# A change to a kernel

A Trainium2 kernel in raw Bass. Each change is traced through the code before it is run; then its result is given, and at the end why.

## The inputs

From the reference program:

~~~python
kernel_name = 'mk_cond_seq_d2_seqx_r4_692fa3'
~~~

The reference program's inputs, by name, type and shape:

~~~text
x: float32 [16, 256, 256]
cond_1024: float32 [16, 256]
mask_BxS_bk1: bool [16, 256]
L0_cond_g1: float32 [256]
L0_cond_g2: float32 [256]
L0_cond_w_qkv: float32 [256, 768]
L0_cond_b_qkv: float32 [768]
L0_cond_w_ao: float32 [256, 256]
L0_cond_b_ao: float32 [256]
L0_cond_w_fc: float32 [256, 2048]
L0_cond_b_fc: float32 [2048]
L0_cond_w_fo: float32 [1024, 256]
L0_cond_b_fo: float32 [256]
L0_cond_w_t1: float32 [256, 512]
L0_cond_b_t1: float32 [512]
L0_cond_w_t2: float32 [256, 1024]
L0_cond_b_t2: float32 [1024]
L1_cond_qkv_w: float32 [768, 256]
L1_cond_qkv_b: float32 [768]
L1_cond_proj_w: float32 [256, 256]
L1_cond_proj_b: float32 [256]
L1_cond_fc1_w: float32 [1024, 256]
L1_cond_fc1_b: float32 [1024]
L1_cond_fc2_w: float32 [256, 1024]
L1_cond_fc2_b: float32 [256]
L1_cond_ada_w: float32 [1536, 256]
L1_cond_ada_b: float32 [1536]
~~~

## The kernel

This version passes the check below. Parts that the changes do not touch are left out, as marked.

~~~python
from contextlib import ExitStack
import numpy as np
import concourse.bass as bass
from concourse import mybir
F32 = mybir.dt.float32
F16 = mybir.dt.float16
U8 = mybir.dt.uint8
ALU = mybir.AluOpType
ACT = mybir.ActivationFunctionType
AX = mybir.AxisListType
P = 128
SEQS, TOK, D, HEADS = 16, 256, 256, 16
HD = D // HEADS
TT = TOK // P
KT = D // P
HID = 4 * D
HT = HID // P
PAIRS = HEADS // 2
ROWS = 64
PARTS = ROWS // HD
MAX_SLOT, MASK_SLOT = 3 * HD, 3 * HD + 2
MAX_UNIT = 64.0
MASK_UNIT = 63232.0
EPS = (float(np.finfo(np.float32).eps), 1e-6)
# ... lines 25 to 43 stand in the diff
        steps += [("hid", HT - 1)]
    else:
        n = HT // 2
        for m in range(n + 2):
# ... lines 48 to 87 stand in the diff
    with ctx:
        def sb(name, shape, dt=F32):
            return ctx.enter_context(nc.sbuf_tensor(name, shape, dt))
# ... lines 91 to 93 left out
        def sem(name):
            if name not in sems:
                sems[name] = ctx.enter_context(nc.semaphore(name))
            return sems[name]
        weights = {}
        chunks = []
        for name, kts, n in (("qkv0", KT, 3 * D), ("ao0", KT, D), ("fc0", KT, 2 * HID), ("fo0", HT, D),
                             ("qkv1", KT, 3 * D), ("ao1", KT, D), ("fc1", KT, HID), ("fo1", HT, D)):
            hi, lo = sb(f"w_{name}_hi", [P, kts, n], F16), sb(f"w_{name}_lo", [P, kts, n], F16)
            weights[name] = (hi, lo)
            src = a[name].rearrange("(k p) n -> p k n", p=P)
            step = max(1, 2048 // n)
# ... lines 106 to 112 stand in the diff
            return 0.5 if chunks[n][0] in ("fo0", "fo1") else 1.0
        def staged(n):
            k, c = chunks[n][2].shape[1:]
            return stage[n % STAGES][:, 0:k * c].rearrange("p (k n) -> p k n", k=k)
        id32, id16 = sb("id32", [P, P]), sb("id16", [P, P], F16)
        consts = sb("consts", [P, 4, TT])
        b_row = sb("b_row", [P, 8 * D])
        b_qkv = (b_row[:, 0:3 * D], b_row[:, 5 * D:8 * D])
# ... lines 121 to 128 left out
        probs = sb("probs", [P, PRING, KT, TOK])
# ... lines 130 to 132 left out
        w_t1 = flat_probs[:, KT * 6 * D:KT * 8 * D].rearrange("p (k n) -> p k n", k=KT)
        w_t2 = [r[:].rearrange("p t c -> p (t c)") for r in (rope_c, rope_s)]
        t1 = sb("t1", [P, 4, SEQS])
        t1_tanh, t1_act = sb("t1_tanh", [P, 2, SEQS]), sb("t1_act", [P, 2, SEQS])
# ... lines 137 to 154 stand in the diff
            rs[s] = sb(f"rs_{s}", [P, 7, TT])
            xn[s] = sb(f"xn_{s}", [P, TT, D])
# ... lines 157 to 176 stand in the diff
        pS = [bank("pS0"), bank("pS1")]
        pX = [bank("pX0"), bank("pX1")]
# ... lines 179 to 184 stand in the diff
            return ap.rearrange("p a b -> p (a b)")
        def over_tiles(ap):
            return ap.unsqueeze(1).to_broadcast([P, TT, ap.shape[-1]])
        class Chain:
            def __init__(self, eng, name, before=0):
                self.eng, self.sem, self.n = eng, sem(name), before
            def link(self, ins):
                ins.then_inc(self.sem, 1)
# ... lines 193 to 200 stand in the diff
            with eng.Fori(2, SEQS - 1) as i:
                for step in iteration(i):
                    do(*step)
            for i in range(SEQS - 1, SEQS + 2):
                for step in iteration(i):
                    do(*step)
        def not_first(s):
            return not (type(s) is int and s == 0)
        def not_last(s):
            return not (type(s) is int and s == SEQS - 1)
# ... lines 211 to 214 left out
        def _(sp):
            sp.dma_start(cond[:], a["cond"].rearrange("(k p) s -> p k s", p=P)).then_inc(sem("cond_in"), 16)
            sp.dma_start(b_col[:], a["b_col"]).then_inc(sem("cols_in"), 16)
            sp.dma_start(w_t1, a["t1"].rearrange("(k p) n -> p k n", p=P)).then_inc(sem("t1_in"), 16)
            for k in range(KT):
                sp.dma_start(w_t2[k], a["t2"][k * P:(k + 1) * P, :]).then_inc(sem("t2_in"), 16)
            sp.dma_start(mask8[:], a["mask"]).then_inc(sem("mask_in"), 16)
            sp.dma_start(gate_b[:], a["gate_b"]).then_inc(sem("gate_b_in"), 16)
            sp.dma_start(w_ada, a["ada"].rearrange("(k p) n -> p k n", p=P)).then_inc(sem("ada_in"), 16)
            sp.dma_start(x0[:], a["x"][0].rearrange("(t p) d -> p t d", p=P)).then_inc(sem("x_in"), 16)
            for n in range(STAGES):
                sp.dma_start(staged(n), chunks[n][1]).then_inc(sem(f"stage{n}_in"), 16)
            sp.dma_start(b_row[:], a["b_row"]).then_inc(sem("rows_in"), 16)
            sp.dma_start(rope[:], a["rope"].rearrange("(t p) c -> p t c", p=P)).then_inc(sem("rope_in"), 16)
            def load_mod(stream, layer, s):
# ... lines 230 to 242 stand in the diff
            sp.dma_start(gates_dram, gates[:]).then_inc(sem("gates_out"), 16)
            sp.wait_ge(sem("mods_out"), 16)
            sp.wait_ge(sem("gates_out"), 16)
# ... lines 246 to 265 stand in the diff
        def _(pool):
            start = Chain(pool, "pool_start")
            start.link(pool.memset(id32[:], 0.0))
            start.link(pool.affine_select(out=id32[:], in_=id32[:], compare_op=ALU.not_equal, fill=1.0, base=0,
# ... lines 270 to 272 left out
            pool.tensor_copy(id16[:], id32[:]).then_inc(sem("ids_made"), 1)
            def rstd(s, layer, seq, job):
# ... lines 275 to 284 left out
                c.link(pool.tensor_tensor(r[:, 4], r[:, 3], r[:, 3], ALU.mult))
                c.link(pool.tensor_tensor(r[:, 5], r[:, 4], r[:, 2], ALU.mult))
                c.link(pool.tensor_tensor(r[:, 4], r[:, 5], consts[:, 0], ALU.mult))
# ... lines 288 to 302 stand in the diff
                    pool.wait_ge(sem("rope_in"), 16)
                for t in range(TT):
# ... lines 305 to 307 left out
                    pool.tensor_tensor(rope_c[:, t].rearrange("p (h c) -> p h c", c=HD), x, cos,
                                       ALU.mult).then_inc(sem("a0_rope"), 1)
                    xp = qk32[:, t].rearrange("p (h i two) -> p h i two", i=HD // 2, two=2)
                    sp_ = rope_s[:, t].rearrange("p (h i two) -> p h i two", i=HD // 2, two=2)
                    for e in range(2):
                        sin = rope[:, t, HD + 8 * e:HD + 8 * e + 8].unsqueeze(1).to_broadcast(
                            [P, 2 * HEADS, HD // 2])
                        pool.tensor_tensor(sp_[:, :, :, e], xp[:, :, :, 1 - e], sin,
                                           ALU.mult).then_inc(sem("a0_rope"), 1)
# ... lines 317 to 326 left out
        def _(act):
# ... lines 328 to 331 left out
            def split_weights(n):
                act.wait_ge(sem(f"stage{n % STAGES}_in"), 16 * (n // STAGES + 1))
                act.activation(chunks[n][2], staged(n), ACT.Copy, scale=halving(n)).then_inc(sem("w_hi"), 1)
            for n in range(last_chunk["ao0"]):
                split_weights(n)
            def modulate(s, layer, seq, job):
                act.wait_ge(sem(f"{s}_turned"), job + 1)
                act.wait_ge(sem(f"mod_{s}{layer}_in"), 16 * (seq + 1))
                m = mod[s, layer]
# ... lines 341 to 368 stand in the diff
                    if h >= PRING:
# ... lines 370 to 383 stand in the diff
                    act.wait_ge(sem("f0_fc"), HT * s + m + 1)
                    if m >= 2:
                        act.wait_ge(sem("f0_hid_lo"), HT * s + m - 1)
                    act.activation(act_work[:, m % 2, 0], pF[m % 2][:, TOK:2 * TOK], ACT.Tanh, scale=0.5,
                                   bias=half_bg[:, m:m + 1]).then_inc(sem("f0_gate"), 1)
                    act.activation(act_work[:, m % 2, 1], pF[m % 2][:, TOK:2 * TOK], ACT.Identity,
                                   bias=b_col[:, HT + m:HT + m + 1]).then_inc(sem("f0_gate"), 1)
                elif stream == "f" and kind == "fc":
# ... lines 392 to 395 left out
                    for j in range(2):
                        act.activation(xs1[:, m % 2, j], pF[m % 2][:, j * TOK:(j + 1) * TOK], ACT.Identity,
                                       bias=b_col[:, 16 + 2 * m + j:17 + 2 * m + j]).then_inc(sem("f1_xs"), 1)
# ... lines 399 to 405 left out
            walk(act, do)
        @block.vector
# ... lines 408 to 417 stand in the diff
            dve.tensor_tensor(cond_silu[:], cond_silu[:], cond[:], ALU.mult).then_inc(sem("cond_silu"), 1)
            dve.wait_ge(sem("cols_in"), 16)
            dve.tensor_scalar(half_bg[:], b_col[:, HT:2 * HT], 0.5, None, ALU.mult).then_inc(sem("half_bg"), 1)
            dve.wait_ge(sem("t1_mm"), 1)
            for m in range(4):
                dve.tensor_scalar(t1[:, m], pS[0][:, m * SEQS:(m + 1) * SEQS], b_col[:, 24 + m:25 + m], None,
                                  ALU.add).then_inc(sem("t1_made"), 1)
# ... lines 425 to 428 left out
            dve.tensor_tensor(t1_act[:], t1_act[:], t1[:, 0:2], ALU.mult).then_inc(sem("t1_act"), 1)
            dve.wait_ge(sem("t2_mm"), 1)
            for m in range(8):
                dve.tensor_scalar(tp[:, m], pS[1][:, m * SEQS:(m + 1) * SEQS], b_col[:, 28 + m:29 + m], None,
                                  ALU.add).then_inc(sem("tp_made"), 1)
            dve.wait_ge(sem("ada_mm"), 1)
            for m in range(12):
                dve.tensor_scalar(ada[:, m], pX[0][:, m * SEQS:(m + 1) * SEQS], b_col[:, 36 + m:37 + m], None,
                                  ALU.add).then_inc(sem("ada_made"), 1)
# ... lines 438 to 440 left out
            for k in range(KT):
                for st in range(2):
# ... lines 443 to 445 left out
                    c.link(dve.tensor_copy(mods[:, :, 4 * st + 2 + k], tp[:, 4 * st + k]))
                    c.link(dve.tensor_scalar(mods[:, :, 8 + 4 * st + k], ada[:, 6 * st + 2 + k], 1.0, None,
                                             ALU.add))
                    c.link(dve.tensor_copy(mods[:, :, 10 + 4 * st + k], ada[:, 6 * st + k]))
            dve.tensor_copy(mods[:, :, 16:18], mask8[:]).then_inc(sem("mods_made"), 1)
            dve.wait_ge(sem("gates_mm"), 1)
            dve.wait_ge(sem("gate_b_in"), 16)
            for st in range(2):
                c.link(dve.tensor_copy(gates[:, 2 * D * st:2 * D * st + D], pX[1][0:SEQS, D * st:D * st + D]))
                ins = dve.tensor_tensor(gates[:, 2 * D * st + D:2 * D * (st + 1)],
                                        gates[:, 2 * D * st:2 * D * st + D],
                                        gate_b[:, D * st:D * st + D], ALU.mult)
                if st == 0:
                    c.link(ins)
                else:
                    ins.then_inc(sem("gates_made"), 1)
            def split_weights(n):
                dve.wait_ge(sem("w_hi"), n + 1)
                dve.scalar_tensor_tensor(out=chunks[n][3], in0=staged(n), scalar=halving(n), in1=chunks[n][2],
                                         op0=ALU.mult, op1=ALU.subtract).then_inc(sem("w_split"), 1)
# ... lines 466 to 468 left out
            def stats(s, layer, seq, job):
                x = source[s, layer]
                if (s, layer) == ("a", 0):
                    dve.wait_ge(sem("x_in"), 16 * (seq + 1))
# ... lines 473 to 479 stand in the diff
                dve.memset(settled[:], 0.0)
                for t in range(TT):
                    dve.bn_aggr(mv[s][:, t], bn6[s][:, t]).then_inc(sem(f"{s}_moments"), 1)
            def norm(s, layer, seq, job):
                dve.wait_ge(sem(f"{s}_moments"), TT * (job + 1))
                dve.wait_ge(sem(f"{s}_rstd"), job + 1)
                for t in range(TT):
                    r = rs[s][:, 6, t:t + 1]
                    if layer == 0:
                        ins = dve.tensor_scalar(xn[s][:, t], source[s, layer][:, t], r, None, ALU.mult)
                    else:
                        ins = dve.tensor_scalar(xn[s][:, t], source[s, layer][:, t], mv[s][:, t, 0:1], r,
                                                ALU.subtract, ALU.mult)
                    ins.then_inc(sem(f"{s}_xn"), 1)
            def split(s, job):
                dve.wait_ge(sem(f"{s}_h32"), KT * (job + 1))
                dve.tensor_copy(hhi[s][:], h32[s][:]).then_inc(sem(f"{s}_hhi"), 1)
# ... lines 497 to 524 stand in the diff
                elif kind == "norm":
                    norm(stream, layer, s, job)
                elif kind == "split":
# ... lines 528 to 534 stand in the diff
                else:
# ... lines 536 to 551 stand in the diff
                            dve.wait_ge(sem("a0_rope"), 3 * TT * s + 3 * (t + 1))
                            ins = dve.tensor_tensor(qkr[:, t], rope_c[:, t], rope_s[:, t], ALU.add)
                        else:
                            dve.wait_ge(sem("a_qk"), TT * job + t + 1)
                            dve.wait_ge(sem("valid_in"), 16 * (s + 1))
# ... lines 557 to 563 stand in the diff
                        dve.memset(qs, 0.0).then_inc(sem("a_slots"), 1)
                        dve.memset(ks, 0.0).then_inc(sem("a_slots"), 1)
                    else:
                        v = valid[:].unsqueeze(2).to_broadcast([P, TT, HEADS])
                        dve.tensor_scalar(qs, v, MASK_UNIT, None, ALU.mult).then_inc(sem("a_slots"), 1)
                        dve.tensor_scalar(ks, v, MASK_UNIT, -MASK_UNIT, ALU.mult, ALU.add).then_inc(
                            sem("a_slots"), 1)
                    for t in range(TT):
                        dve.wait_ge(sem("a_qkr"), TT * job + t + 1)
                        both = []
                        for rows, c0, again, lo in ((q_rows, 0, 2, 1), (k_rows, D, 1, 2)):
# ... lines 575 to 577 left out
                            dve.tensor_copy(part[:, :, 0:again + 1:again],
                                            x.unsqueeze(2).to_broadcast([P, HEADS, 2, HD])).then_inc(
# ... lines 580 to 584 left out
                elif kind == "score":
                    _, t, p = step
# ... lines 587 to 590 left out
                elif kind == "max":
# ... lines 592 to 596 left out
                    dve.tensor_scalar(hi, m, 1 / MAX_UNIT, None, ALU.mult).then_inc(sem("a_max_hi"), 1)
                    dve.wait_ge(sem("a_max_hi"), TT * job + t + 1)
# ... lines 599 to 617 stand in the diff
                if kind != "hid":
                    return
# ... lines 620 to 623 left out
                dve.scalar_tensor_tensor(out=work[:, 0], in0=work[:, 0], scalar=1.0, in1=work[:, 1], op0=ALU.add,
                                         op1=ALU.mult).then_inc(sem("f0_silu"), 1)
                dve.wait_ge(sem("f0_silu"), n)
                dve.scalar_tensor_tensor(out=work[:, 0], in0=pF[m % 2][:, 0:TOK], scalar=b_col[:, m:m + 1],
                                         in1=work[:, 0], op0=ALU.add, op1=ALU.mult).then_inc(sem("f0_hid"), 1)
# ... lines 629 to 655 left out
        def _(pe):
            def small(dst, w, x, n, arrived, signal):
                pe.wait_ge(sem(arrived), 16 * (KT if arrived == "t2_in" else 1))
                for m in range(n):
                    for k in range(KT):
                        ins = pe.matmul(dst[:, m * SEQS:(m + 1) * SEQS], w[k][:, m * P:(m + 1) * P], x[:, k],
                                        start=(k == 0), stop=(k == KT - 1))
                ins.then_inc(sem(signal), 1)
# ... lines 664 to 671 left out
            for st in range(2):
                for k in range(KT):
                    ins = pe.transpose(pX[1][0:SEQS, D * st + P * k:D * st + P * (k + 1)],
                                       ada[:, 6 * st + 4 + k], id32[:])
            ins.then_inc(sem("gates_mm"), 1)
# ... lines 677 to 683 stand in the diff
                        ins = pe.transpose(turned[s][:, k * TOK + t * P:k * TOK + (t + 1) * P],
                                           xn[s][:, t, k * P:(k + 1) * P], id32[:])
                ins.then_inc(sem(f"{s}_turned"), 1)
            def three(dst, terms):
                todo = [(l, r) for lh, ll, rh, rl in terms for l, r in ((lh, rh), (lh, rl), (ll, rh))]
                for n, (l, r) in enumerate(todo):
                    ins = pe.matmul(dst, l, r, start=(n == 0), stop=(n == len(todo) - 1))
                return ins
            def weights_ready(name, s):
                if static_start(s):
                    pe.wait_ge(sem("w_split"), last_chunk[name])
            def by_tokens(dst, hi, lo, w, t, cols, kts=KT):
                wh, wl = weights[w]
                tok = slice(t * P, (t + 1) * P)
                return three(dst, [(hi[:, k, tok], lo[:, k, tok], wh[:, k, cols], wl[:, k, cols])
                                   for k in range(kts)])
            def by_features(dst, s, w, m):
                wh, wl = weights[w]
# ... lines 702 to 708 stand in the diff
                ins.then_inc(sem("a_rows_turned"), 1)
            def do(stream, step, layer, s, job):
                kind = step if type(step) in (str, int) else step[0]
                if stream == "w":
                    return
                if kind == "norm":
                    turn_normed(stream, job)
                elif kind == "qkv":
                    weights_ready(f"qkv{layer}", s)
# ... lines 718 to 741 stand in the diff
                    pe.wait_ge(sem("a_max_slots"), TT * job + t + 1)
                    turn_rows(q_rows, t, 4 + t)
                elif kind == "exp":
# ... lines 745 to 756 stand in the diff
                    g = step[1]
                    pe.wait_ge(sem("a_exp"), HEADS * job + 4 * g + 4)
                    if g == 2:
                        pe.wait_ge(sem("a_oT"), 2 * job + 1)
                    for k in range(KT):
# ... lines 762 to 790 stand in the diff
                    if m == 0:
                        weights_ready(f"fc{layer}", s)
                        pe.wait_ge(sem("f_h"), job + 1)
                    if layer == 0:
# ... lines 795 to 797 left out
                        by_features(pF[m % 2][:, TOK:2 * TOK], "f", "fc0", HT + m).then_inc(sem("f0_fc"), 1)
                    else:
# ... lines 800 to 802 left out
                        by_features(pF[m % 2][:, TOK:2 * TOK], "f", "fc1", 2 * m + 1).then_inc(sem("f1_fc"), 1)
# ... lines 804 to 809 left out
                              HT).then_inc(sem("f_fo"), 1)
# ... lines 811 to 816 left out
def kernel(**inputs):
# ... lines 818 to 820 left out
    def rows(n, *names):
        row = np.concatenate([v[k] for k in names])
        return np.broadcast_to(row, (n, row.size))
    def cols(*names):
# ... lines 825 to 850 left out
~~~

## The check

Each version is built for the chip and then run in the instruction-level simulator with its race detector on. The run must end, and the outputs must be finite and agree with the reference within bounds. A version can fail by a data race, a semaphore race, a deadlock, NaN or inf, wrong values, a read of memory that it has not written, or a refusal by the build. The simulator fills memory that was never written with NaN and refuses most reads of bytes that still belong to an earlier tile.

## Change 1, to the kernel above

~~~diff
--- before.py
+++ after.py
@@ -25,19 +25,25 @@
 SCALE = HD ** -0.5
 GELU_C, GELU_A = float(np.sqrt(2.0 / np.pi)), 0.044715
 PRING = 8
-def attention_steps():
-    steps = ["stats", "norm", "split", "qkv", "rot", "slots", "turn"]
-    for t in range(TT):
-        steps += [("score", t, p) for p in range(PAIRS)] + [("max", t)]
+def spread(steps, begin, end):
+    return [(begin + (end - begin) * n / max(1, len(steps) - 1), s) for n, s in enumerate(steps)]
+def front_steps():
+    steps = [(0.0, "stats"), (0.07, "norm"), (0.12, "split"), (0.16, "qkv"), (0.22, "rot"), (0.27, "slots"),
+             (0.32, "turn")]
+    steps += spread([("score", 0, p) for p in range(PAIRS)] + [("max", 0)], 0.38, 0.67)
+    return steps + spread([("score", 1, p) for p in range(PAIRS)] + [("max", 1)], 0.68, 0.97)
+def back_steps():
+    steps = []
     for h in range(HEADS):
         steps.append(("exp", h))
         if h % 4 == 1 and h > 4:
             steps.append(("values", h // 4 - 1))
         if h == 10:
-            steps.append(("heads", 0))
-    return steps + [("values", 3), ("heads", 1), "on", "on_turn", "proj", "res"]
+            steps.append(("evict", 0))
+    steps = spread(steps + [("values", 3), ("evict", 1)], 0.0, 0.7)
+    return steps + [(0.74, "heads"), (0.78, "on"), (0.83, "on_turn"), (0.9, "proj"), (0.96, "res")]
 def ffn_steps(layer):
-    steps = ["stats", "norm", "split"]
+    steps = []
     if layer == 0:
         for m in range(HT):
             steps += [("fc", m)] + ([("hid", m - 1)] if m else [])
@@ -48,40 +54,29 @@
             steps += [("fc", m)] if m < n else []
             steps += [("arg", m - 1)] if 1 <= m <= n else []
             steps += [("hid", m - 2)] if m >= 2 else []
-    return steps + [("fo", 0), ("fo", 1), "res"]
-def merged(attention, ffn):
-    if not attention or not ffn:
-        return [("a", s) for s in attention] + [("f", s) for s in ffn]
-    out, k = [], 0
-    for n, s in enumerate(attention):
-        out.append(("a", s))
-        while k < len(ffn) and (k + 1) * len(attention) <= (n + 1) * len(ffn):
-            out.append(("f", ffn[k]))
-            k += 1
-    return out + [("f", s) for s in ffn[k:]]
+    steps = [(0.01, "stats"), (0.08, "norm"), (0.13, "split")] + spread(steps, 0.18, 0.84)
+    return steps + [(0.87, ("fo", 0)), (0.93, ("fo", 1)), (0.98, "res")]
 def job0(s):
     return 0 if type(s) is int and s == 0 else s * 2 - 1
 def job1(s):
     return 2 * SEQS - 1 if type(s) is int and s == SEQS - 1 else s * 2 + 2
-def iteration(i, first_weights=()):
+def iteration(u, first_weights=()):
     out = []
-    full = type(i) is not int
-    a0 = full or i < SEQS
-    f1 = full or 2 <= i
-    a1 = full or 1 <= i <= SEQS
-    f0 = full or i < SEQS
-    for slot, (has_a, la, sa, ja, has_f, lf, sf, jf) in enumerate((
-        (a0, 0, i, job0, f1, 1, i - 2, job1),
-        (a1, 1, i - 1, job1, f0, 0, i, job0),
+    for slot, jobs in enumerate((
+        (("b", 1, u - 2), ("a", 0, u), ("f", 0, u - 1)),
+        (("b", 0, u), ("a", 1, u - 1), ("f", 1, u - 2)),
     )):
-        steps = merged(attention_steps() if has_a else [], ffn_steps(lf) if has_f else [])
-        todo = list(first_weights[slot]) if first_weights else []
-        for n, (stream, step) in enumerate(steps):
-            if todo and n % 3 == 1:
-                out.append(("w", todo.pop(0), 0, 0, 0))
-            layer, s, j = (la, sa, ja) if stream == "a" else (lf, sf, jf)
-            out.append((stream, step, layer, s, j(s)))
-        out += [("w", k, 0, 0, 0) for k in todo]
+        placed = []
+        for stream, layer, s in jobs:
+            if type(u) is int and not 0 <= s < SEQS:
+                continue
+            steps = {"a": front_steps, "b": back_steps}[stream]() if stream != "f" else ffn_steps(layer)
+            job = (job1 if layer else job0)(s)
+            placed += [(at, (stream, step, layer, s, job)) for at, step in steps]
+        if first_weights:
+            placed += spread([("w", k, 0, 0, 0) for k in first_weights[slot]], 0.05, 0.9)
+        placed.sort(key=lambda x: x[0])
+        out += [x for _, x in placed]
     return out
 def build(nc, a, out):
     ctx = ExitStack()
@@ -106,7 +101,7 @@
             for k in range(0, kts, step):
                 e = min(k + step, kts)
                 chunks.append((name, src[:, k:e, :], hi[:, k:e, :], lo[:, k:e, :]))
-        STAGES = 3
+        STAGES = 2
         stage = [sb(f"stage{n}", [P, 2048]) for n in range(STAGES)]
         last_chunk = {name: n + 1 for n, (name, *_) in enumerate(chunks)}
         def halving(n):
@@ -137,18 +132,18 @@
         tp = sb("tp", [P, 8, SEQS])
         ada = sb("ada", [P, 12, SEQS])
         mask8, mods = sb("mask8", [P, SEQS, TT], U8), sb("mods", [P, SEQS, 18])
-        gate_b = sb("gate_b", [SEQS, 2 * D])
+        gate_b = sb("gate_bias", [SEQS, 2 * D])
         gates = sb("gates", [SEQS, 4 * D])
         mods_dram = nc.dram_tensor("mods_dram", (SEQS, P, 18), F32, kind="Internal").ap()
         gates_dram = nc.dram_tensor("gates_dram", (SEQS, 4 * D), F32, kind="Internal").ap()
         mod = {("a", 0): sb("mod_a0", [P, 4]), ("a", 1): sb("mod_a1", [P, 4]),
                ("f", 0): sb("mod_f0", [P, 4]), ("f", 1): sb("mod_f1", [P, 4])}
         valid = sb("valid", [P, TT])
-        gate = {"a": sb("gate_a", [P, 2, D]), "f": sb("gate_f", [P, 2, D])}
+        gate = {"b": sb("gate_b", [P, 2, D]), "f": sb("gate_f", [P, 2, D])}
         x0, x1, x2, x3, y = (sb(n, [P, TT, D]) for n in ("x0", "x1", "x2", "x3", "y"))
         source = {("a", 0): x0, ("f", 0): x1, ("a", 1): x2, ("f", 1): x3}
-        target = {("a", 0): x1, ("f", 0): x2, ("a", 1): x3, ("f", 1): y}
-        bn6, mv, rs, xn, h32, hhi, hlo, xb, gated = {}, {}, {}, {}, {}, {}, {}, {}, {}
+        target = {("b", 0): x1, ("f", 0): x2, ("b", 1): x3, ("f", 1): y}
+        bn6, mv, rs, xn, h32, hhi, hlo, xb = {}, {}, {}, {}, {}, {}, {}, {}
         for s in "af":
             bn6[s] = sb(f"bn6_{s}", [P, TT, 6])
             mv[s] = sb(f"mv_{s}", [P, TT, 2])
@@ -157,20 +152,25 @@
             h32[s] = sb(f"h32_{s}", [P, KT, TOK])
             hhi[s] = sb(f"hhi_{s}", [P, KT, TOK], F16)
             hlo[s] = sb(f"hlo_{s}", [P, KT, TOK], F16)
-            xb[s] = sb(f"xb_{s}", [P, TT, D])
-            gated[s] = xn[s]
+        for key in ("b", 0), ("b", 1), ("f", 0):
+            xb[key] = sb(f"xb_{key[0]}{key[1]}", [P, TT, D])
+        xb["f", 1] = xb["f", 0]
         settled = sb("settled", [P, 1])
         qk32 = sb("qk32", [P, TT, 2 * D])
         qkr = rope_c
         q_rows = sb("q_rows", [P, TT, HEADS, ROWS], F16)
         k_rows = sb("k_rows", [P, TT, HEADS, ROWS], F16)
-        qT = sb("qT", [P, PAIRS, TOK], F16)
-        kT = sb("kT", [P, PAIRS, 2, TOK], F16)
-        v_ones = sb("v_ones", [P, TT, HEADS, 2 * HD])
+        qT = [sb("qT", [P, PAIRS, TOK], F16)[:],
+              stage[1][:, 0:1024].bitcast(F16).rearrange("p (r t) -> p r t", r=PAIRS)]
+        kT = [sb("kT", [P, PAIRS, 2, TOK], F16)[:],
+              stage[0][:, :].bitcast(F16).rearrange("p (r e t) -> p r e t", r=PAIRS, e=2)]
+        v_ones = [sb("v_ones", [P, TT, HEADS, 2 * HD])[:],
+                  stage[1][:, 1024:2048].rearrange("p (t h c) -> p t h c", t=TT, h=HEADS)]
         neg_max = sb("neg_max", [P, TT, HEADS])
         oT = sb("oT", [P, 2, 2, TOK])
         den = sb("den", [P, TT, HEADS, 1])
         on = sb("on", [P, TT, D])
+        gated = {"b": on, "f": xn["f"]}
         ohi, olo = sb("ohi", [P, KT, TOK], F16), sb("olo", [P, KT, TOK], F16)
         xs1, act_work = sb("xs1", [P, 2, 2, TOK]), sb("act_work", [P, 2, 2, TOK])
         hid_hi, hid_lo = sb("hid_hi", [P, HT, TOK], F16), sb("hid_lo", [P, HT, TOK], F16)
@@ -179,6 +179,7 @@
         pV, pT = bank("pV"), bank("pT")
         pF = [bank("pF0"), bank("pF1")]
         turned = {"a": pT, "f": pF[0]}
+        rows_bank = [pS[0], pS[1], pT, pS[1], pT, pT]
         def tiles(ap, n=2):
             return ap.rearrange("p (t c) -> p t c", t=n)
         def flat(ap):
@@ -193,8 +194,8 @@
                 self.n = self.n + 1
                 self.eng.wait_ge(self.sem, self.n)
         def walk(eng, do, loop=True):
-            lw = [list(range(last_chunk["ao0"], last_chunk["fo0"])),
-                  list(range(last_chunk["fo0"], len(chunks)))]
+            lw = [list(range(last_chunk["ao0"], last_chunk["fc0"])),
+                  list(range(last_chunk["fc0"], len(chunks))) + ["end"]]
             for i in range(2):
                 for step in iteration(i, lw if i == 0 else ()):
                     do(*step)
@@ -230,13 +231,13 @@
                 col = 8 * layer + (4 if stream == "f" else 0)
                 sp.dma_start(mod[stream, layer][:], mods_dram[s, :, col:col + 4]).then_inc(
                     sem(f"mod_{stream}{layer}_in"), 16)
-                if layer:
-                    c = 0 if stream == "a" else 2 * D
-                    sp.dma_start(gate[stream][:].rearrange("p g d -> p (g d)"),
-                                 gates_dram[s, c:c + 2 * D].partition_broadcast(P)).then_inc(
-                                     sem(f"gate_{stream}_in"), 16)
-                    if stream == "a":
-                        sp.dma_start(valid[:], mods_dram[s, :, 16:18]).then_inc(sem("valid_in"), 16)
+                if (stream, layer) == ("a", 1):
+                    sp.dma_start(valid[:], mods_dram[s, :, 16:18]).then_inc(sem("valid_in"), 16)
+            def load_gate(stream, s):
+                c = 0 if stream == "b" else 2 * D
+                sp.dma_start(gate[stream][:].rearrange("p g d -> p (g d)"),
+                             gates_dram[s, c:c + 2 * D].partition_broadcast(P)).then_inc(
+                                 sem(f"gate_{stream}_in"), 16)
             sp.wait_ge(sem("mods_made"), 1)
             sp.dma_start(mods_dram.rearrange("s p c -> p s c"), mods[:]).then_inc(sem("mods_out"), 16)
             sp.wait_ge(sem("gates_made"), 1)
@@ -246,20 +247,31 @@
             for stream in "af":
                 for layer in range(2):
                     load_mod(stream, layer, 0)
+            load_gate("b", 0)
+            load_gate("f", 0)
             for n in range(STAGES, len(chunks)):
                 sp.wait_ge(sem("w_split"), n - STAGES + 1)
                 sp.dma_start(staged(n), chunks[n][1]).then_inc(sem(f"stage{n % STAGES}_in"), 16)
             def do(stream, step, layer, s, job):
-                if step != "res":
-                    return
-                sp.wait_ge(sem(f"{stream}_done"), job + 1)
-                if (stream, layer) == ("f", 1):
-                    sp.dma_start(out[s].rearrange("(t p) d -> p t d", p=P), y[:]).then_inc(sem("y_out"), 16)
-                if not_last(s):
-                    if (stream, layer) == ("a", 0):
-                        sp.dma_start(x0[:], a["x"][s + 1].rearrange("(t p) d -> p t d", p=P)).then_inc(
-                            sem("x_in"), 16)
-                    load_mod(stream, layer, s + 1)
+                if (stream, step) == ("a", ("max", 1)):
+                    if not_last(s):
+                        sp.wait_ge(sem("a_qT"), 4 * (job + 1))
+                        load_mod("a", layer, s + 1)
+                        if layer == 0:
+                            sp.wait_ge(sem("a0_xb"), s + 1)
+                            sp.dma_start(x0[:], a["x"][s + 1].rearrange("(t p) d -> p t d", p=P)).then_inc(
+                                sem("x_in"), 16)
+                elif step == "res":
+                    if (stream, layer) == ("b", 0) or (stream == "b" and not not_last(s)):
+                        return
+                    sp.wait_ge(sem(f"{stream}_done"), job + 1)
+                    if (stream, layer) == ("f", 1):
+                        sp.dma_start(out[s].rearrange("(t p) d -> p t d", p=P), y[:]).then_inc(sem("y_out"), 16)
+                    if not_last(s):
+                        if stream == "f":
+                            load_mod("f", layer, s + 1)
+                        if layer:
+                            load_gate(stream, s + 1)
             walk(sp, do)
             sp.wait_ge(sem("y_out"), 16 * SEQS)
         @block.gpsimd
@@ -288,15 +300,19 @@
                 c.link(pool.tensor_tensor(r[:, 5], r[:, 4], consts[:, 3], ALU.add))
                 pool.tensor_tensor(r[:, 6], r[:, 3], r[:, 5], ALU.mult).then_inc(sem(f"{s}_rstd"), 1)
             def with_bias(s, layer, seq, job):
-                pool.wait_ge(sem(f"{s}_done"), job)
+                to = "b" if s == "a" else "f"
+                if s == "f":
+                    pool.wait_ge(sem("f_done"), job)
+                elif not_first(seq):
+                    pool.wait_ge(sem("b_done"), (job1 if layer else job0)(seq - 1) + 1)
                 if layer == 0:
                     if static_start(seq):
                         pool.wait_ge(sem("rows_in"), 16)
                     bias = b_ao0 if s == "a" else b_fo0
                 else:
-                    pool.wait_ge(sem(f"gate_{s}_in"), 16 * (seq + 1))
-                    bias = gate[s][:, 1]
-                pool.tensor_tensor(xb[s][:], source[s, layer][:], over_tiles(bias), ALU.add).then_inc(
+                    pool.wait_ge(sem(f"gate_{to}_in"), 16 * (seq + 1))
+                    bias = gate[to][:, 1]
+                pool.tensor_tensor(xb[to, layer][:], source[s, layer][:], over_tiles(bias), ALU.add).then_inc(
                     sem(f"{s}{layer}_xb"), 1)
             def rotate(seq, job):
                 if static_start(seq):
@@ -341,28 +357,33 @@
                 for k in range(KT):
                     act.activation(h32[s][:, k], turned[s][:, k * TOK:(k + 1) * TOK], ACT.Identity,
                                    bias=m[:, 2 + k:3 + k], scale=m[:, k:k + 1]).then_inc(sem(f"{s}_h32"), 1)
-            def keep_turned(job, n):
+            def keep_turned(layer, job, n):
                 act.wait_ge(sem("a_rows_turned"), 6 * job + n + 1)
                 t = n % 2
-                src = (pT, pV)[t][:, :].bitcast(F16).rearrange("p (r c) -> p r c", r=PAIRS)
+                src = rows_bank[n][:, :].bitcast(F16).rearrange("p (r c) -> p r c", r=PAIRS)
                 cols = slice(t * P, (t + 1) * P)
                 if n < 2:
                     for e in range(2):
                         rows = slice(e * ROWS, (e + 1) * ROWS)
-                        act.activation(kT[rows, :, e, cols], src[rows], ACT.Copy).then_inc(sem("a_kT"), 1)
+                        act.activation(kT[layer][rows, :, e, cols], src[rows], ACT.Copy).then_inc(sem("a_kT"), 1)
                 else:
-                    act.activation(qT[:, :, cols], src, ACT.Copy).then_inc(sem("a_qT"), 1)
+                    act.activation(qT[layer][:, :, cols], src, ACT.Copy).then_inc(sem("a_qT"), 1)
             def do(stream, step, layer, s, job):
                 kind = step if type(step) is str or type(step) is int else step[0]
                 if stream == "w":
-                    split_weights(step)
+                    if step != "end":
+                        split_weights(step)
                 elif kind == "norm":
                     modulate(stream, layer, s, job)
                 elif kind == "turn":
+                    if not_first(s):
+                        act.wait_ge(sem("b_done"), (job1 if layer else job0)(s - 1) + 1)
+                    elif layer:
+                        act.wait_ge(sem("stages_over"), 2)
                     for n in range(4):
-                        keep_turned(job, n)
+                        keep_turned(layer, job, n)
                 elif kind == "max":
-                    keep_turned(job, 4 + step[1])
+                    keep_turned(layer, job, 4 + step[1])
                 elif kind == "exp":
                     h = step[1]
                     act.wait_ge(sem("a_scoresT"), HEADS * job + h + 1)
@@ -370,14 +391,14 @@
                         act.wait_ge(sem("a_values"), 4 * job + h // 4 - 1)
                     act.activation(probs[:, h % PRING].rearrange("p k t -> p (k t)"), pX[h % 2][:, :], ACT.Exp,
                                    scale=SCALE).then_inc(sem("a_exp"), 1)
-                elif kind == "heads":
+                elif kind == "evict":
                     g = step[1]
                     act.wait_ge(sem("a_values"), 4 * job + 2 * g + 2)
                     act.activation(oT[:, g].rearrange("p q t -> p (q t)"), pV[:, :], ACT.Copy).then_inc(
                         sem("a_oT"), 1)
                 elif kind == "on_turn":
                     act.wait_ge(sem("a_on_turned"), job + 1)
-                    act.activation(ohi[:].rearrange("p k t -> p (k t)"), pT[:, :], ACT.Copy).then_inc(
+                    act.activation(ohi[:].rearrange("p k t -> p (k t)"), pV[:, :], ACT.Copy).then_inc(
                         sem("a_ohi"), 1)
                 elif stream == "f" and kind == "fc" and layer == 0:
                     m = step[1]
@@ -408,10 +429,10 @@
         def _(dve):
             dve.memset(q_rows[:], 0.0).then_inc(sem("rows_made"), 1)
             dve.memset(k_rows[:], 0.0).then_inc(sem("rows_made"), 1)
-            dve.memset(kT[:], 0.0).then_inc(sem("rows_made"), 1)
+            dve.memset(kT[0], 0.0).then_inc(sem("rows_made"), 1)
             dve.wait_ge(sem("rows_made"), 3)
             dve.memset(k_rows[:, :, :, MAX_SLOT:MAX_SLOT + 2], MAX_UNIT).then_inc(sem("rows_made"), 1)
-            dve.memset(v_ones[:], 1.0).then_inc(sem("ones_made"), 1)
+            dve.memset(v_ones[0], 1.0).then_inc(sem("ones_made"), 1)
             c = Chain(dve, "mod_part")
             dve.wait_ge(sem("cond_tanh"), 1)
             c.link(dve.tensor_scalar(cond_silu[:], cond_tanh[:], 0.5, 0.5, ALU.mult, ALU.add))
@@ -473,7 +494,7 @@
                 elif s == "a":
                     dve.wait_ge(sem("f_done"), job0(seq) + 1)
                 else:
-                    dve.wait_ge(sem("a_done"), (job1 if layer else job0)(seq) + 1)
+                    dve.wait_ge(sem("b_done"), (job1 if layer else job0)(seq) + 1)
                 for t in range(TT):
                     dve.bn_stats(bn6[s][:, t], x[:, t]).then_inc(sem(f"{s}_bn"), 1)
                 dve.wait_ge(sem(f"{s}_bn"), TT * (job + 1))
@@ -497,28 +518,28 @@
                 dve.wait_ge(sem(f"{s}_hhi"), job + 1)
                 dve.tensor_tensor(hlo[s][:], h32[s][:], hhi[s][:], ALU.subtract).then_inc(sem(f"{s}_h"), 1)
             def residual(s, layer, seq, job):
-                bank_ = pV if s == "a" else pF[0]
-                if s == "a":
-                    dve.wait_ge(sem("a_proj"), job + 1)
-                else:
-                    dve.wait_ge(sem("f_fo"), TT * (job + 1))
-                dve.wait_ge(sem(f"{s}{layer}_xb"), seq + 1)
+                dve.wait_ge(sem("a_proj"), job + 1) if s == "b" else dve.wait_ge(sem("f_fo"), TT * (job + 1))
+                dve.wait_ge(sem(f"{'a' if s == 'b' else 'f'}{layer}_xb"), seq + 1)
                 if (s, layer) == ("f", 1):
                     if not_first(seq):
                         dve.wait_ge(sem("y_out"), 16 * seq)
                 elif not_first(seq):
-                    dve.wait_ge(sem({("a", 0): "f0_xb", ("f", 0): "a1_xb", ("a", 1): "f1_xb"}[s, layer]), seq)
-                total = tiles(bank_[:, :])
+                    dve.wait_ge(sem({("b", 0): "f0_xb", ("f", 0): "a1_xb", ("b", 1): "f1_xb"}[s, layer]), seq)
+                total = tiles((pX[0] if s == "b" else pF[0])[:, :])
                 if layer:
                     dve.tensor_tensor(gated[s][:], total, over_tiles(gate[s][:, 0]), ALU.mult).then_inc(
                         sem(f"{s}1_gated"), 1)
                     dve.wait_ge(sem(f"{s}1_gated"), seq + 1)
                     total = gated[s][:]
-                dve.tensor_tensor(target[s, layer][:], total, xb[s][:], ALU.add).then_inc(
+                dve.tensor_tensor(target[s, layer][:], total, xb[s, layer][:], ALU.add).then_inc(
                     sem(f"{s}_done"), 1)
             def do(stream, step, layer, s, job):
                 kind = step if type(step) in (str, int) else step[0]
-                if stream == "w":
+                if step == "end":
+                    dve.wait_ge(sem("w_split"), len(chunks))
+                    dve.memset(kT[1], 0.0).then_inc(sem("stages_over"), 1)
+                    dve.memset(v_ones[1], 1.0).then_inc(sem("stages_over"), 1)
+                elif stream == "w":
                     split_weights(step)
                 elif kind == "stats":
                     stats(stream, layer, s, job)
@@ -528,7 +549,7 @@
                     split(stream, job)
                 elif kind == "res":
                     residual(stream, layer, s, job)
-                elif stream == "a":
+                elif stream in "ab":
                     attention(kind, step, layer, s, job)
                 elif layer == 0:
                     ffn0(kind, step, s)
@@ -536,16 +557,20 @@
                     ffn1(kind, step, s)
             def attention(kind, step, layer, s, job):
                 if kind == "qkv":
-                    if type(s) is int and s == 0:
+                    if not_first(s):
+                        dve.wait_ge(sem("b_done"), (job1 if layer else job0)(s - 1) + 1)
+                    else:
                         dve.wait_ge(sem("ones_made"), 1)
+                        if layer:
+                            dve.wait_ge(sem("stages_over"), 2)
                     for t in range(TT):
                         dve.wait_ge(sem("a_qkv"), TT * job + t + 1)
                         dve.tensor_tensor(qk32[:, t], pS[t][:, :], b_qkv[layer][:, 0:2 * D], ALU.add).then_inc(
                             sem("a_qk"), 1)
-                        dve.tensor_tensor(v_ones[:, t, :, 0:HD],
-                                          pX[t][:, 0:D].rearrange("p (h c) -> p h c", c=HD),
-                                          b_qkv[layer][:, 2 * D:3 * D].rearrange("p (h c) -> p h c", c=HD),
-                                          ALU.add).then_inc(sem("a_v"), 1)
+                    dve.tensor_tensor(v_ones[layer][:, :, :, 0:HD],
+                                      pT[:, :].rearrange("p (t h c) -> p t h c", t=TT, c=HD),
+                                      over_tiles(b_qkv[layer][:, 2 * D:3 * D]).rearrange(
+                                          "p t (h c) -> p t h c", c=HD), ALU.add).then_inc(sem("a_v"), 1)
                 elif kind == "rot":
                     for t in range(TT):
                         if layer == 0:
@@ -557,7 +582,7 @@
                             ins = dve.tensor_scalar(qkr[:, t], qk32[:, t], valid[:, t:t + 1], None, ALU.mult)
                         ins.then_inc(sem("a_qkr"), 1)
                 elif kind == "slots":
-                    dve.wait_ge(sem("a_v"), TT * (job + 1))
+                    dve.wait_ge(sem("a_v"), job + 1)
                     qs, ks = q_rows[:, :, :, MASK_SLOT], k_rows[:, :, :, MASK_SLOT]
                     dve.memset(q_rows[:, :, :, MAX_SLOT:MAX_SLOT + 2], 0.0).then_inc(sem("a_slots"), 1)
                     if layer == 0:
@@ -599,19 +624,19 @@
                     dve.scalar_tensor_tensor(out=lo, in0=m, scalar=1 / MAX_UNIT, in1=hi, op0=ALU.mult,
                                              op1=ALU.subtract).then_inc(sem("a_max_slots"), 1)
                 elif kind == "on":
-                    dve.wait_ge(sem("a_heads"), 2 * job + 2)
+                    dve.wait_ge(sem("a_heads"), job + 1)
                     for t in range(TT):
-                        o = pS[t][:, :].rearrange("p (h c) -> p h c", c=2 * HD)
+                        o = pX[t][:, :].rearrange("p (h c) -> p h c", c=2 * HD)
                         dve.reciprocal(den[:, t], o[:, :, HD:HD + 1]).then_inc(sem("a_den"), 1)
                     for t in range(TT):
-                        o = pS[t][:, :].rearrange("p (h c) -> p h c", c=2 * HD)
+                        o = pX[t][:, :].rearrange("p (h c) -> p h c", c=2 * HD)
                         dve.wait_ge(sem("a_den"), TT * job + t + 1)
                         dve.tensor_tensor(on[:, t].rearrange("p (h c) -> p h c", c=HD), o[:, :, 0:HD],
                                           den[:, t].to_broadcast([P, HEADS, HD]), ALU.mult).then_inc(
                                               sem("a_on"), 1)
                 elif kind == "on_turn":
                     dve.wait_ge(sem("a_ohi"), job + 1)
-                    dve.tensor_tensor(olo[:].rearrange("p k t -> p (k t)"), pT[:, :],
+                    dve.tensor_tensor(olo[:].rearrange("p k t -> p (k t)"), pV[:, :],
                                       ohi[:].rearrange("p k t -> p (k t)"), ALU.subtract).then_inc(
                                           sem("a_o"), 1)
             def ffn0(kind, step, s):
@@ -677,7 +702,7 @@
             pe.wait_ge(sem("gates_made"), 1)
             pe.wait_ge(sem("rows_made"), 4)
             def turn_normed(s, job):
-                pe.wait_ge(sem(f"{s}_done"), job)
+                pe.wait_ge(sem("a_qT"), 4 * job) if s == "a" else pe.wait_ge(sem("f_done"), job)
                 for t in range(TT):
                     pe.wait_ge(sem(f"{s}_xn"), TT * job + t + 1)
                     for k in range(KT):
@@ -702,7 +727,7 @@
                 c = slice(m * P, (m + 1) * P)
                 return three(dst, [(wh[:, k, c], wl[:, k, c], hhi[s][:, k], hlo[s][:, k]) for k in range(KT)])
             def turn_rows(rows, t, n):
-                dst = (pT, pV)[t][:, :].bitcast(F16)
+                dst = rows_bank[n][:, :].bitcast(F16)
                 for p in range(PAIRS):
                     ins = pe.transpose(dst[:, p * P:(p + 1) * P],
                                        rows[:, t, 2 * p:2 * p + 2].rearrange("p h c -> p (h c)"), id16[:])
@@ -718,24 +743,26 @@
                     pe.wait_ge(sem("a_h"), job + 1)
                     for t in range(TT):
                         by_tokens(pS[t][:, :], hhi["a"], hlo["a"], f"qkv{layer}", t, slice(0, 2 * D))
-                        by_tokens(pX[t][:, 0:D], hhi["a"], hlo["a"], f"qkv{layer}", t,
+                        by_tokens(pT[:, t * D:(t + 1) * D], hhi["a"], hlo["a"], f"qkv{layer}", t,
                                   slice(2 * D, 3 * D)).then_inc(sem("a_qkv"), 1)
                 elif kind == "turn":
                     pe.wait_ge(sem("a_slots"), 3 * (job + 1))
                     for t in range(TT):
                         pe.wait_ge(sem("a_rows"), 4 * job + 2 * (t + 1))
                         turn_rows(k_rows, t, t)
-                    for t in range(TT):
-                        pe.wait_ge(sem("a_kT"), 4 * job + 2 * (t + 1))
-                        turn_rows(q_rows, t, 2 + t)
+                    pe.wait_ge(sem("a_v"), job + 1)
+                    turn_rows(q_rows, 0, 2)
+                    pe.wait_ge(sem("a_kT"), 4 * (job + 1))
+                    turn_rows(q_rows, 1, 3)
                 elif kind == "score":
                     _, t, p = step
                     n = t * PAIRS + p
-                    pe.wait_ge(sem("a_qT"), 4 * job + t + 1)
+                    if n == 0:
+                        pe.wait_ge(sem("a_qT"), 4 * job + 2)
                     if n >= 2:
                         pe.wait_ge(sem("a_max"), 16 * job + n - 1)
-                    pe.matmul(pS[p % 2][:, :], qT[:, p, t * P:(t + 1) * P],
-                              kT[:, p].rearrange("p e t -> p (e t)"), start=True, stop=True).then_inc(
+                    pe.matmul(pS[p % 2][:, :], qT[layer][:, p, t * P:(t + 1) * P],
+                              kT[layer][:, p].rearrange("p e t -> p (e t)"), start=True, stop=True).then_inc(
                                   sem("a_scores"), 1)
                 elif kind == "max":
                     t = step[1]
@@ -745,12 +772,13 @@
                     h = step[1]
                     if h == 0:
                         pe.wait_ge(sem("a_qT"), 4 * job + 4)
-                        pe.wait_ge(sem("a_v"), TT * (job + 1))
+                        pe.wait_ge(sem("a_v"), job + 1)
+                        pe.wait_ge(sem("b_done"), job)
                     if h >= 2:
                         pe.wait_ge(sem("a_exp"), HEADS * job + h - 1)
                     for k in range(KT):
                         ins = pe.matmul(pX[h % 2][:, k * TOK:(k + 1) * TOK],
-                                        kT[:, h // 2, h % 2, k * P:(k + 1) * P], qT[:, h // 2],
+                                        kT[layer][:, h // 2, h % 2, k * P:(k + 1) * P], qT[layer][:, h // 2],
                                         start=True, stop=True)
                     ins.then_inc(sem("a_scoresT"), 1)
                 elif kind == "values":
@@ -762,29 +790,30 @@
                         for j in range(4):
                             h = 4 * g + j
                             ins = pe.matmul(pV[32 * j:32 * j + 32, (g % 2) * TOK:(g % 2 + 1) * TOK],
-                                            v_ones[:, k, h], probs[:, h % PRING, k],
+                                            v_ones[layer][:, k, h], probs[:, h % PRING, k],
                                             start=(k == 0), stop=(k == KT - 1))
                     ins.then_inc(sem("a_values"), 1)
                 elif kind == "heads":
-                    g = step[1]
-                    pe.wait_ge(sem("a_oT"), 2 * job + g + 1)
-                    for q in range(2):
-                        for t in range(TT):
-                            c = (2 * g + q) * P
-                            ins = pe.transpose(pS[t][:, c:c + P], oT[:, g, q, t * P:(t + 1) * P], id32[:])
+                    pe.wait_ge(sem("a_exp"), HEADS * (job + 1))
+                    for g in range(2):
+                        pe.wait_ge(sem("a_oT"), 2 * job + g + 1)
+                        for q in range(2):
+                            for t in range(TT):
+                                c = (2 * g + q) * P
+                                ins = pe.transpose(pX[t][:, c:c + P], oT[:, g, q, t * P:(t + 1) * P], id32[:])
                     ins.then_inc(sem("a_heads"), 1)
                 elif kind == "on_turn":
                     for t in range(TT):
                         pe.wait_ge(sem("a_on"), TT * job + t + 1)
                         for k in range(KT):
-                            ins = pe.transpose(pT[:, k * TOK + t * P:k * TOK + (t + 1) * P],
+                            ins = pe.transpose(pV[:, k * TOK + t * P:k * TOK + (t + 1) * P],
                                                on[:, t, k * P:(k + 1) * P], id32[:])
                     ins.then_inc(sem("a_on_turned"), 1)
                 elif kind == "proj":
                     weights_ready(f"ao{layer}", s)
                     pe.wait_ge(sem("a_o"), job + 1)
                     for t in range(TT):
-                        ins = by_tokens(pV[:, t * D:(t + 1) * D], ohi, olo, f"ao{layer}", t, slice(0, D))
+                        ins = by_tokens(pX[0][:, t * D:(t + 1) * D], ohi, olo, f"ao{layer}", t, slice(0, D))
                     ins.then_inc(sem("a_proj"), 1)
                 elif kind == "fc":
                     m = step[1]
~~~

### Trace

**Step 1. Hunks in diff order.**
- Step lists: attention is split into front ("a") and back ("b"); `iteration(u)` places b1(u-2), a0(u), f0(u-1), then b0(u), a1(u-1), f1(u-2), sorted by a fraction.
- `STAGES` goes from 3 to 2.
- The gate bias tensor is renamed `"gate_bias"`; `gate` is keyed "b"/"f" with a tensor `"gate_b"`; `target` and `xb` are rekeyed.
- `qT`, `kT`, `v_ones` become pairs, the layer-1 copies lying over `stage`; `gated["b"]` is `on`; `rows_bank` is added.
- `walk`: weights are split differently, with an "end" marker.
- SP: `load_gate` is added; x0 and mod loads move to `("max", 1)`.
- Pool `with_bias`: waits on `b_done` and `gate_{to}_in`.
- ACT: `keep_turned` uses layer copies, waits on `b_done` and `stages_over`; `on_turn` reads pV.
- DVE: "end" memsets, v from pT in one instruction, residual from pX[0], heads from pX.
- PE: v into pT, `rows_bank`, heads into pX, on_turn into pV, proj into pX[0].

**Step 2. Do job numbers match trip order?** Front: u=0 a0(0) job 0; u=1 a0(1) job 1, a1(0) job 2; u=2 a0(2) job 3, a1(1) job 4; u=15 jobs 29, 30; u=16 a1(15) job 31. Back: u=0 b0(0) 0; u=1 b0(1) 1; u=2 b1(0) 2, b0(2) 3; u=17 b1(15) 31. f: f0(0) 0 at u=1, f0(1) 1 and f1(0) 2 at u=2, f1(15) 31 at u=17. All sequences are dense, and the tail `range(SEQS - 1, SEQS + 2)` reaches 17.

**Step 3. Weights with two stages.** Chunks: qkv0, ao0, two of fc0, fo0, qkv1, ao1, fc1, fo1, nine in all. `lw[0]` is 2, 3; `lw[1]` is 4 to 8 plus "end". SP waits `w_split >= n - 1` before refilling `n % 2`, and ACT waits `16 * (n // STAGES + 1)`: chunk 8 needs stage0 at 80, its fifth load. "end" sorts last at 0.9, so its `w_split` wait for 9 follows every DVE split. The u=0 work needs only loads SP issues before the chunk loop. No cycle.

**Step 4. Layer-1 buffers over the stages.** kT[1]: 8*2*256 = 4096 fp16 = 8192 bytes, exactly stage[0]. qT[1]: 2048 fp16 = 4096 bytes, v_ones[1]: 2*16*32 fp32 = 4096 bytes, together stage[1]. The memsets follow all splits. a1(0) occurs at u=1 with integer s=0, so ACT and DVE both wait `stages_over` 2. Later trips wait the previous `b_done`. This closes.

**Step 5. Dynamic ao1 weights.** b1(0) falls in the Fori at u=2, and `static_start` is not printed. DVE itself waits `w_split` 9 at "end", and PE's later waits on DVE results such as `a_o` follow that, so the weights are ordered even without the explicit wait.

**Step 6. PSUM pT between query turns.** `rows_bank` puts n=4 and n=5 both in pT, and PE's max step waits only on `a_max_slots`. Does anything order ACT's copy of n=4 before PE writes n=5? No direct wait does. At u=0 slot 0, ACT performs the split at 0.9 after that copy, DVE waits for its `w_hi`, and `a_max_slots` comes later. With b present, PE waits `a_oT` at heads (0.74), after ACT's eviction. With f0 present, DVE's hid waits on ACT's `f0_gate`. The Trainium skill's PSUM page says ScalarE's queue is strict FIFO, so later ACT signals carry the earlier copy. The order is indirect but present.

**Step 7. The gate load under its semaphore name.** `load_gate` increments `sem(f"gate_{stream}_in")`, which for "b" is `gate_b_in`. The start block still has `sp.dma_start(gate_b[:], a["gate_b"]).then_inc(sem("gate_b_in"), 16)`, and DVE waits `sem("gate_b_in"), 16` for it. `sem(name)` caches by name: `if name not in sems`. The tensor was renamed to avoid a clash, but the semaphore was not. Are they the same counter? Yes; nothing printed renames either.

**Step 8. Counts on that counter.**
- Bias load: 16. `load_gate("b", 0)`: 32. `load_gate("b", 1)` after b1(0): 48.
- DVE's own wait for 16 is sound: `load_gate("b", 0)` follows `gates_made`, which follows that wait.
- Pool, a1(0): `pool.wait_ge(sem(f"gate_{to}_in"), 16 * (seq + 1))` asks for 16, which the bias load alone meets. It then reads `gate["b"][:, 1]`, which `load_gate("b", 0)` writes.

Does another wait order that DMA's completion first? SP never waits on it. DVE waits only for 16. The later SP loads complete on other semaphores, and the DMA page of the Trainium skill says completion is not FIFO per issuing engine and only the completion semaphore orders dependants. Nothing orders Pool's read after the write.

**Step 9. The next trip.** At u=2, b1(0)'s residual raises `b_done` to 3. SP waits for 3 and then issues `load_gate("b", 1)`. Pool for a1(1) waits `b_done` for job1(0)+1 = 3 and `gate_b_in` for 32. 32 is already there from the load for sequence 0. Pool's add and the DMA rewriting `gate["b"]` are released by the same increment: read and write overlap in real time, and the bias can be sequence 0's. DVE's `gate[s][:, 0]` read waits `a1_xb` and has no wait on the gate load's own count.

**Step 10. The rest briefly.** x0 reload: `a_qT` at 4(job+1) covers norm, `a0_xb` covers Pool's read. `load_mod("a", 1)` rewrites `valid` after the rows are turned, so its readers are finished. pX[0]: PE waits `b_done` at job before exp 0, covering the residual's read of the previous proj. Heads write pX after `a_exp` 16(job+1). SBUF: one stage (8 KiB) leaves and one xb (2 KiB) is added, so space shrinks.

**Step 11. Weighing.** The shared `gate_b_in` makes every Pool wait for the back gate one load short. The access is unordered from a1(0) on every schedule, and at a1(1) a live DMA meets the read. A stale-count view could call it a semaphore fault, and stale gates would give wrong values, but the unordered Pool read against the DMA write into `gate["b"]` comes first. The forecast is a data race in SBUF.

Verdict before the run: it fails with a data race (chance of passing: 4 in 100).

### Result

The version failed with a data race.

~~~text
RaceCondition: Single-core race (core 0)
READ(gate_b) without proper synchronization with prior op WRITE(gate_b) that updates gate_b_in to 48, but this READ only waited on gate_b_in >= 32. The prior op is SDMA packets on HWDGE queue of SP (qSPDynamicHW) engines 0,1,2,3,4,5,6,7,8,9,10,11,12,13,14,15 (#36 on engine 0).
Prior Instruction I-123 :  SP DMACopy out=[dt.float32@gate_b_set:[[512, 128], [1, 512]], R64[SP_bcreg0_lo:SP_bcreg0_hi]] in=[dt.float32@gates_dram_set:R[SP_tmp_121][[0, 128], [1, 512]], R64[SP_bcreg0_lo:SP_bcreg0_hi]] queue=qSPDynamicHW mode=Copy oob_is_err=True cce_op=AluOpType.bypass single_packet=False ant_dge_precooked=True  update:S[gate_b_in]+=16
Current Instruction I-472 :  PL TensorTensor wait:S[gate_b_in]>=R[Pool_tmp_469] out=[dt.float32@xb_b1_set:[[512, 128], [1, 512]]] in=[dt.float32@x2_set:[[512, 128], [1, 512]], dt.float32@gate_b_set+256:[[512, 128], [0, 2], [1, 256]]] op=AluOpType.add  update:S[a1_xb]++1
~~~

## Trying a fix

Steps 7 to 9 found it: the startup bias load supplies 16 of Pool's 32 in I-472, so I-123's increment to 48, which delivers sequence 1's gates, goes unawaited. The bias load and DVE's wait need a separate counter; `gate_f_in` has no such second user.

~~~diff
--- before.py
+++ after.py
@@ -221,5 +221,5 @@
                 sp.dma_start(w_t2[k], a["t2"][k * P:(k + 1) * P, :]).then_inc(sem("t2_in"), 16)
             sp.dma_start(mask8[:], a["mask"]).then_inc(sem("mask_in"), 16)
-            sp.dma_start(gate_b[:], a["gate_b"]).then_inc(sem("gate_b_in"), 16)
+            sp.dma_start(gate_b[:], a["gate_b"]).then_inc(sem("gate_bias_in"), 16)
             sp.dma_start(w_ada, a["ada"].rearrange("(k p) n -> p k n", p=P)).then_inc(sem("ada_in"), 16)
             sp.dma_start(x0[:], a["x"][0].rearrange("(t p) d -> p t d", p=P)).then_inc(sem("x_in"), 16)
@@ -471,5 +471,5 @@
             dve.tensor_copy(mods[:, :, 16:18], mask8[:]).then_inc(sem("mods_made"), 1)
             dve.wait_ge(sem("gates_mm"), 1)
-            dve.wait_ge(sem("gate_b_in"), 16)
+            dve.wait_ge(sem("gate_bias_in"), 16)
             for st in range(2):
                 c.link(dve.tensor_copy(gates[:, 2 * D * st:2 * D * st + D], pX[1][0:SEQS, D * st:D * st + D]))
~~~

`gate_b_in` now counts only `load_gate("b", ...)`: 16 for sequence 0 and 32 for sequence 1, matching `16 * (seq + 1)`. DVE's gate read follows through `a1_xb`, and the next reload waits for `b_done`. The patch costs one semaphore and no SBUF. The remaining risk is a second fault hidden by the first, chiefly in the indirect order of the two query turns through `pT` or in left-out lines; the printed waits appear to cover it. Chance of passing: 85 in 100.

The patched version passed the check.

The pass confirms that, with `gate_bias_in` for the startup load, the back gate's waits hold in the simulator and no second fault shows; the patched version was not run on a chip. It cures the fault, adds no order beyond the intended wait and gives up no part of the change. The forecast's care over left-out lines is settled only for this check. The printed lines show no other name shared in this way.

## Why change 1 failed

`sem` returns one semaphore per name, so by its count alone a wait on a shared semaphore vouches for a load only when that count cannot be reached without that load's own 16. By the Trainium skill's DMA page, a load's data has landed once its full increment has arrived. Before the change the stream key was "a", and `gate_a_in` counted apart from the bias. A chip could be harmed: Pool can read old or half-written gates (not run).

The trace in hindsight. Step 7 found the shared name, and step 9 the reported pair, with its 32; the 48 is counted in step 8. Step 9's "released by the same increment" is too strong: both wait for it, but Pool's add also needs x2, which DVE writes for f0(1) at 0.98, after b1(0)'s residual at 0.96, so the two can overlap but need not. Step 8 is false in "Nothing orders Pool's read after the write" for a1(0), and so is step 11's "unordered from a1(0) on every schedule". Weight chunks 2 to 8 are loaded after `load_gate("b", 0)` on the same 16 engines; by the DMA page an increment lands after every earlier write of its engine, and x2 needs chunks 2 to 4. The message fits: it reports 48 against 32, not 32 against 16. Step 1's "x0 and mod loads move" holds only for the "a" loads; the f ones stay at "res". Step 3's sentence on the u=0 work holds for the attention steps only: the splits of chunks 2 to 8 also stand at u=0, and they need loads of the chunk loop. Step 6 leaves out the second slot of u=16, where a1(15) runs with f1(14) and with neither a back part nor f0. Steps 5 and 6 lean partly on left-out lines, as does the order in that slot; the patched version raised no fault there.

To carry over. When a change renames stream keys that are formatted into semaphore names, list every resulting name against the fixed names already in use, and recount each wait: one extra load on a shared counter lets every later wait whose count leaves it out pass a load early.
